# A change to a kernel

A Trainium2 kernel in Tile for eight cores. Each change is traced through the code before it is run; then its result is given, and at the end why.

## The inputs

From the reference program:

~~~python
kernel_name = 'mk_flamingo_gated_d1_seqx_r4_3ae2ac'
~~~

The reference program's inputs, by name, type and shape, before any split over the cores:

~~~text
x: bfloat16 [8, 512, 256]
ctx_1024: bfloat16 [8, 512, 256]
g_xattn: bfloat16 [1]
g_ffn: bfloat16 [1]
L0_xattn_Wq: bfloat16 [256, 256]
L0_xattn_bq: bfloat16 [256]
L0_xattn_Wk: bfloat16 [256, 256]
L0_xattn_bk: bfloat16 [256]
L0_xattn_Wv: bfloat16 [256, 256]
L0_xattn_bv: bfloat16 [256]
L0_xattn_Wo: bfloat16 [256, 256]
L0_xattn_bo: bfloat16 [256]
L0_ffn_clip_x: bfloat16 [1]
L0_ffn_clip_down: bfloat16 [1]
L0_ffn_w_gate: bfloat16 [704, 256]
L0_ffn_w_up: bfloat16 [704, 256]
L0_ffn_w_down: bfloat16 [256, 704]
~~~

## The kernel

This version passes the check below.

~~~python
import contextlib
import ml_dtypes
import numpy as np
import concourse.bass as bass
import concourse.tile as tile
from concourse import mybir
from concourse.libnrt import CoreAddress, get_dma_mask_from_physical, logical_to_physical_core_id
F32 = mybir.dt.float32
BF16 = mybir.dt.bfloat16
F16 = mybir.dt.float16
I8 = mybir.dt.int8
ALU = mybir.AluOpType
ACT = mybir.ActivationFunctionType
AX = mybir.AxisListType
ENG = mybir.EngineType
MAGIC = 12582912.0
C16 = 1536.0
ALL = ("core_a", "core_b", "hbm")
GRP = [list(range(8))]
def input_shard_spec():
    return {"x": (None, ALL, None), "ctx_1024": (None, ALL, None)}
def kernel(tc, ins, outs):
    nc = tc.nc
    out = outs[0]
    x, ctx = ins["x"], ins["ctx_1024"]
    V, S, G, T = nc.vector, nc.scalar, nc.gpsimd, nc.tensor
    cm = np.zeros((128, 132), np.float32)
    p = np.arange(128)
    cm[:, :128] = np.eye(128)
    cm[:, 128] = (p % 32) < 16
    cm[:, 129] = (p % 32) >= 16
    cm[:, 130] = -cm[:, 129]
    cdram = nc.inline_tensor(cm)
    bdram = nc.inline_tensor(np.eye(128).astype(ml_dtypes.bfloat16))
    es = contextlib.ExitStack()
    with es:
        cp = es.enter_context(tc.sbuf_pool(name="const", bufs=1))
        wp = es.enter_context(tc.sbuf_pool(name="work", bufs=1))
        ps = es.enter_context(tc.psum_pool(name="ps", bufs=1))
        psc_ctx = tc.psum_pool(name="psc", bufs=1)
        psc = psc_ctx.__enter__()
        cx = cp.tile([128, 4, 256], BF16, name="cx")
        xt = cp.tile([128, 4, 256], BF16, name="xt")
        identb = cp.tile([128, 128], BF16, name="identb")
        cst = cp.tile([128, 132], F32, name="cst")
        w_sb = {n: cp.tile([128, 2, 256], BF16, name="w" + n) for n in ("Wq", "Wk", "Wv", "Wo")}
        def ld_w(eng, n):
            eng.dma_start(out=w_sb[n][:], in_=ins["L0_xattn_" + n][:, :].rearrange("(c p) n -> p c n", p=128))
        nc.sync.dma_start(out=cx[:], in_=ctx[:, :, :].flatten().rearrange("(t p d) -> p t d", p=128, d=256))
        nc.scalar.dma_start(out=identb[:], in_=bdram[:])
        ld_w(nc.sync, "Wk")
        nc.sync.dma_start(out=xt[:], in_=x[:, :, :].flatten().rearrange("(t p d) -> p t d", p=128, d=256))
        nc.sync.dma_start(out=cst[:], in_=cdram[:])
        ld_w(nc.sync, "Wq")
        ld_w(nc.sync, "Wv")
        wgu = cp.tile([128, 2, 6, 256], BF16, name="wgu")
        wd = cp.tile([128, 2, 704], BF16, name="wd")
        for i, n in enumerate(("L0_ffn_w_gate", "L0_ffn_w_up")):
            nc.sync.dma_start(out=wgu[:, i, 0:5, :], in_=ins[n][0:640, :].rearrange("(c p) d -> p c d", p=128))
            nc.sync.dma_start(out=wgu[0:64, i, 5, :], in_=ins[n][640:704, :])
        nc.sync.dma_start(out=wd[:], in_=ins["L0_ffn_w_down"][:, :].rearrange("(c p) i -> p c i", p=128))
        ld_w(nc.sync, "Wo")
        bq3 = cp.tile([1, 2, 256], BF16, name="bq3")
        nc.scalar.dma_start(out=bq3[:, 1, :], in_=ins["L0_xattn_bk"][:].unsqueeze(0))
        nc.scalar.dma_start(out=bq3[:, 0, :], in_=ins["L0_xattn_bq"][:].unsqueeze(0))
        bo = cp.tile([128, 256], BF16, name="bo")
        bvb = cp.tile([128, 256], BF16, name="bvb")
        sc4 = cp.tile([128, 4], BF16, name="sc4")
        identf = cst[:, :128]
        identh = cp.tile([128, 128], F16, name="identh")
        one1 = cp.tile([1, 128], BF16, name="one1")
        tbf = cp.tile([128, 256], F32, name="tbf")
        tbh = cp.tile([128, 2, 256], F16, name="tbh")
        th512 = cp.tile([128, 1], F32, name="th512")
        ones16 = cp.tile([128, 1], F16, name="ones16")
        negc = cp.tile([128, 1], F32, name="negc")
        mhalf = cp.tile([128, 4], F32, name="mhalf")
        c16 = cp.tile([128, 1], F32, name="c16")
        dummy = cp.tile([128, 1], F32, name="dummy")
        Qbd = wp.tile([128, 4, 8, 4, 64], F16, name="Qbd")
        wkd = cp.tile([128, 2, 16, 2, 16], BF16, name="wkd")
        wqd = cp.tile([128, 2, 16, 2, 16], BF16, name="wqd")
        bqkd = cp.tile([1, 2, 16, 2, 16], BF16, name="bqkd")
        bqkf = cp.tile([128, 2, 4], F32, name="bqkf")
        front = wp.tile([128, 8192], F16, name="front", tag="E3")
        mKA = front[:, 0:1024].rearrange("p (i k q b) -> p i k q b", i=16, k=2, q=4)
        mKB = front[:, 1024:2048].rearrange("p (i k q b) -> p i k q b", i=16, k=2, q=4)
        xnT = front[:, 2048:4096].rearrange("p (a c t) -> p a c t", a=2, c=2)
        mV = front[0:64, 4096:6144].rearrange("p (b d) -> p b d", b=8)
        KA = wp.tile([128, 8, 16, 2, 4, 8], F16, name="KA")
        KB = wp.tile([128, 8, 16, 2, 4, 8], F16, name="KB")
        Vs = wp.tile([128, 4, 8, 256], F16, name="Vs")
        def dup_w(dst, n, eng):
            for d in range(2):
                eng.tensor_copy(out=dst[:, :, :, d, :], in_=w_sb[n][:].rearrange("p c (h d) -> p c h d", d=16))
        with tc.manual_schedule(engines={ENG.PE, ENG.Activation, ENG.DVE, ENG.Pool}):
            wz = cp.tile([128, 512], BF16, name="wz")
            def warm(n, tag="m"):
                pw = (ps if tag == "m" else psc).tile([128, 512], F32, name="pw", tag=tag, bufs=4 if tag == "m" else 2)
                for _ in range(n):
                    T.matmul(pw[:], lhsT=wz[:, 0:128], rhs=wz[:], start=True, stop=True)
            V.memset(wz[:], 0.0)
            G.memset(negc[:], -3.0)
            G.memset(one1[:], 1.0)
            G.memset(ones16[:], 1.0)
            S.activation(out=dummy[:], in_=negc[:], func=ACT.Exp)
            V.memset(Qbd[:, 0:3], 0.0)
            nc.gpsimd.dma_start(out=bvb[:], in_=ins["L0_xattn_bv"][:].partition_broadcast(128))
            for i, n in enumerate(("g_xattn", "g_ffn", "L0_ffn_clip_x", "L0_ffn_clip_down")):
                nc.gpsimd.dma_start(out=sc4[:, i:i + 1], in_=ins[n][:].partition_broadcast(128))
            nc.gpsimd.dma_start(out=bo[:], in_=ins["L0_xattn_bo"][:].partition_broadcast(128))
            G.memset(mhalf[:], -0.5)
            G.memset(Qbd[:, 3], 0.0)
            G.memset(c16[:], C16)
            warm(7)
            cT = wp.tile([128, 2, 512], BF16, name="cT")
            ptc = []
            for dc in range(2):
                pt = ps.tile([128, 512], BF16, name="ptc", tag="m", bufs=4)
                for t in range(4):
                    T.transpose(pt[:, t * 128:(t + 1) * 128], cx[:, t, dc * 128:(dc + 1) * 128], identb[:])
                ptc.append(pt)
            dup_w(wkd, "Wk", V)
            S.copy(out=cT[:, 0], in_=ptc[0][:])
            V.tensor_copy(out=cT[:, 1], in_=ptc[1][:])
            for d in range(2):
                V.tensor_copy(out=bqkd[:, :, :, d, :], in_=bq3[:, 0:2].rearrange("p c (h d) -> p c h d", d=16))
            pb0 = psc.tile([128, 2, 4], F32, name="pb0", tag="sc", bufs=2)
            for i in range(2):
                for qd in range(4):
                    T.matmul(pb0[:, i, qd:qd + 1], lhsT=bqkd[:, i, qd * 4:qd * 4 + 4].rearrange("p a b c -> p (a b c)"), rhs=one1[:, 0:1], start=True, stop=True)
            V.tensor_copy(out=bqkf[:], in_=pb0[:])
            st1 = wp.tile([128, 4, 6], F32, name="st1")
            mv = wp.tile([128, 4, 2], F32, name="mv1")
            ve1 = wp.tile([128, 4], F32, name="ve1")
            rs = wp.tile([128, 4], F32, name="rs1")
            for t in range(4):
                V.bn_stats(out=st1[:, t, :], in_=xt[:, t, :])
            for t in range(4):
                V.bn_aggr(out=mv[:, t, :], in_=st1[:, t, :])
            V.tensor_scalar(out=ve1[:], in0=mv[:, :, 1], scalar1=1e-5, scalar2=None, op0=ALU.add)
            for t in range(4):
                G.tensor_tensor(out=rs[:, t:t + 1], in0=ve1[:, t:t + 1], in1=mhalf[:, t:t + 1], op=ALU.pow)
            bqs = cp.tile([128, 4], F32, name="bqs")
            for qd in range(4):
                pk = ps.tile([128, 8, 2, 2, 16], F32, name="pk", tag="m", bufs=4)
                for dc in range(2):
                    T.matmul(pk[:], lhsT=wkd[:, dc, qd * 4:qd * 4 + 4].rearrange("p a b c -> p (a b c)"), rhs=cT[:, dc, :], start=dc == 0, stop=dc == 1)
                for kp, m_ in enumerate((mKA, mKB)):
                    S.activation(out=m_[:, :, :, qd, :].rearrange("p i k b -> p b k i"), in_=pk[:, :, kp], func=ACT.Identity, bias=bqkf[:, 1, qd:qd + 1])
            V.tensor_scalar(out=bqs[:], in0=bqkf[:, 0, :], scalar1=0.25, scalar2=None, op0=ALU.mult)
            ccm = tc.collective(replica_groups=GRP, shared_outs=[KA[:], KB[:], Vs[:]], sems=3)
            cc = ccm.__enter__()
            flat = "p r i k q b -> p r (i k q b)"
            for K_, m_, sem in ((KA, mKA, cc.sems[0]), (KB, mKB, cc.sems[1])):
                inc = cc.remote_dma_broadcast_einops(K_[:].rearrange(flat), m_.rearrange("p i k q b -> p (i k q b)"), remote_sem=sem, repeat="R p f -> S p R f")
                cc.wait_inc(sem, inc, acquire=[K_[:]])
            xn = wp.tile([128, 4, 256], F32, name="xn")
            for t in range(4):
                V.tensor_scalar(out=xn[:, t, :], in0=xt[:, t, :], scalar1=mv[:, t, 0:1], scalar2=rs[:, t:t + 1],
                                op0=ALU.subtract, op1=ALU.mult)
            dup_w(wqd, "Wq", G)
            warm(3)
            pts = [ps.tile([128, 512], F32, name="pt", tag="m", bufs=4) for dc in range(2)]
            for t in range(4):
                for dc in range(2):
                    T.transpose(pts[dc][:, t * 128:(t + 1) * 128], xn[:, t, dc * 128:(dc + 1) * 128], identf)
            for dc in range(2):
                S.copy(out=xnT[:, 0, dc, :], in_=pts[dc][:])
                V.tensor_tensor(out=xnT[:, 1, dc, :], in0=pts[dc][:], in1=xnT[:, 0, dc, :], op=ALU.subtract)
            warm(2)
            V.tensor_copy(out=identh[:], in_=identf)
            th = cp.tile([128, 4], F32, name="th")
            S.activation(out=th[:, 0:2], in_=sc4[:, 0:2], func=ACT.Tanh)
            S.activation(out=th[:, 2:4], in_=sc4[:, 2:4], func=ACT.Tanh, scale=0.5)
            pqs = []
            for qd in range(4):
                pq = ps.tile([128, 512], F32, name="pq", tag="m", bufs=4)
                n = 0
                for hl in range(2):
                    for dc in range(2):
                        T.matmul(pq[:], lhsT=wqd[:, dc, qd * 4:qd * 4 + 4].rearrange("p a b c -> p (a b c)"), rhs=xnT[:, hl, dc, :], start=n == 0, stop=n == 3)
                        n += 1
                pqs.append(pq)
            def q1(qd):
                qh = front[:, 6144 + 512 * (qd % 2):6656 + 512 * (qd % 2)]
                tq_ = wp.tile([128, 512], F32, name="qt", tag="qf", bufs=2)
                S.activation(out=qh, in_=pqs[qd][:], func=ACT.Identity, scale=0.25, bias=bqs[:, qd:qd + 1])
                G.tensor_scalar(out=tq_[:], in0=qh, scalar1=cst[:, 130:131], scalar2=bqs[:, qd:qd + 1], op0=ALU.mult, op1=ALU.add)
                return tq_
            def q2(qd, tq_):
                qs = front[:, 7168 + 512 * (qd % 2):7680 + 512 * (qd % 2)]
                V.scalar_tensor_tensor(out=qs, in0=pqs[qd][:], scalar=0.25, in1=tq_[:], op0=ALU.mult, op1=ALU.add)
                for hh in range(4):
                    o = Qbd[32 * hh:32 * hh + 32, qd, :, hh, :]
                    i_ = qs[32 * hh:32 * hh + 32, :].rearrange("p (b q) -> p b q", b=8)
                    if hh == 3:
                        S.copy(out=o, in_=i_)
                    else:
                        (G if hh == 2 else V).tensor_copy(out=o, in_=i_)
            t0_ = q1(0)
            t1_ = q1(1)
            q2(0, t0_)
            t0_ = q1(2)
            q2(1, t1_)
            t1_ = q1(3)
            q2(2, t0_)
            q2(3, t1_)
            def vproj(i):
                pv = ps.tile([128, 256], F32, name="pv", tag="m", bufs=4)
                for dc in range(2):
                    T.matmul(pv[:], lhsT=cT[:, dc, i * 128:i * 128 + 128], rhs=w_sb["Wv"][:, dc, :], start=dc == 0, stop=dc == 1)
                for j in range(2):
                    V.tensor_tensor(out=mV[:, 2 * i + j, :], in0=pv[64 * j:64 * j + 64, :], in1=bvb[64 * j:64 * j + 64, :], op=ALU.add)
            def vsend():
                inc = 0
                for kc in range(4):
                    inc += cc.remote_dma_broadcast_einops(Vs[:, kc].rearrange("p b d -> p (b d)"), mV[kc * 16:kc * 16 + 16].rearrange("p b d -> p (b d)"),
                                                          remote_sem=cc.sems[2], repeat="R p f -> S (R p) f")
                cc.wait_inc(cc.sems[2], inc, acquire=[Vs[:]])
                ccm.__exit__(None, None, None)
            par = cp.tile([128, 2], F32, name="par")
            V.tensor_scalar(out=par[:], in0=cst[:, 128:130], scalar1=1.0 / 512, scalar2=None, op0=ALU.mult)
            V.tensor_scalar(out=th512[:], in0=th[:, 0:1], scalar1=512.0, scalar2=None, op0=ALU.mult)
            sg = cp.tile([128, 2], F32, name="sg")
            V.tensor_scalar(out=sg[:], in0=th[:, 2:4], scalar1=1.0, scalar2=0.5 / 127.0, op0=ALU.add, op1=ALU.mult)
            idx_ = cp.tile([128, 128], F32, name="idx_")
            idh_ = cp.tile([128, 128], F32, name="idh_")
            V.tensor_scalar(out=idx_[:], in0=identf, scalar1=sg[:, 0:1], scalar2=-1.0, op0=ALU.mult, op1=ALU.mult)
            V.tensor_scalar(out=idh_[:], in0=identf, scalar1=sg[:, 1:2], scalar2=None, op0=ALU.mult)
            def kview(kc, qd, b):
                return (KA, KB)[kc // 2][:, :, :, kc % 2, qd, b].rearrange("p r i -> p (r i)")
            E = [wp.tile([128, 8, 1024], F16, name=f"E{kc}") for kc in range(4)]
            rr = wp.tile([128, 4, 64], F32, name="rr")
            rb = wp.tile([128, 4, 1, 64], F16, name="rb")
            am = wp.tile([128, 14], F32, name="am")
            ainv = wp.tile([128, 14], F32, name="ainv")
            pS = {}
            def scores(s):
                kc, b = divmod(s, 8)
                pe = psc.tile([128, 1024], F32, name="pe", tag="sc", bufs=2)
                for qd in range(4):
                    if s == 0:
                        warm(4 if qd < 2 else 3)
                    T.matmul(pe[:, qd * 256:(qd + 1) * 256], lhsT=kview(kc, qd, b),
                             rhs=Qbd[:, qd, b].rearrange("p a q -> p (a q)"), start=True, stop=True)
                w = 512 if s == 31 else 1024
                for o in range(0, 1024, w):
                    S.activation(out=E[kc][:, b, o:o + w], in_=pe[:, o:o + w], func=ACT.Exp, bias=negc[:])
            def pre(eng, kc, b):
                pp = wp.tile([128, 1024], F16, name="pp", bufs=2)
                eng.tensor_tensor(out=pp[:], in0=E[kc][:, b], in1=E[kc][:, b + 1], op=ALU.add)
                return pp[:]
            def sums(kc, src, first=False, last=False):
                if first:
                    pS[kc] = ps.tile([128, 64], F32, name="pS", tag="m", bufs=4)
                for g in range(16):
                    T.matmul(pS[kc][:], lhsT=identh[:], rhs=src[:, g * 64:(g + 1) * 64], start=first and g == 0, stop=last and g == 15)
            po2 = {}
            def av(kc, b):
                if b // 2 not in po2:
                    po2[b // 2] = ps.tile([128, 2, 2, 2, 64], F32, name="po", tag="m", bufs=4)
                po = po2[b // 2]
                for half in range(2):
                    for j in range(4):
                        hp = half * 4 + j
                        T.matmul(po[32 * j:32 * j + 32, half, :, b % 2, :], lhsT=Vs[:, kc, b, 32 * hp:32 * hp + 32],
                                 rhs=E[kc][:, b, hp * 128:hp * 128 + 128],
                                 start=kc == 0 and b % 2 == 0 and half == 0,
                                 stop=kc == 3 and b % 2 == 1 and half == 1, tile_position=(0, 32 * j))
            def recips(kc):
                V.reciprocal(out=rr[:, kc], in_=pS[kc][:])
                V.tensor_scalar(out=rb[:, kc, 0, :], in0=rr[:, kc], scalar1=th512[:], scalar2=None, op0=ALU.mult)
            def mult(eng, kc, b):
                ev = E[kc][:, b].rearrange("p (g q) -> p g q", q=64)
                eng.tensor_tensor(out=ev, in0=ev, in1=rb[:, kc].to_broadcast([128, 16, 64]), op=ALU.mult)
            okh = wp.tile([128, 4, 64], F16, name="okh")
            cnt = wp.tile([128, 2], F16, name="cnt")
            okn = wp.tile([1, 1], mybir.dt.int32, name="okn")
            def guard(k0, k1):
                V.tensor_scalar(out=okh[:, k0:k1], in0=rr[:, k0:k1], scalar1=1.0 / 6.0e4, scalar2=None, op0=ALU.is_ge)
                V.scalar_tensor_tensor(out=okh[:, k0:k1], in0=rr[:, k0:k1], scalar=50.0, in1=okh[:, k0:k1], op0=ALU.is_le, op1=ALU.mult,
                                       accum_out=cnt[:, k0 // 3:k0 // 3 + 1])
            def wquant(i, c):
                if i < 2:
                    tq = wp.tile([128, 256], F16, name="tq", bufs=2)
                    src, sc = wgu[:, i, c, :], ainv[:, i * 6 + c:i * 6 + c + 1]
                else:
                    tq = wp.tile([128, 704], F16, name="tq2")
                    src, sc = wd[:, c, :], ainv[:, 12 + c:13 + c]
                G.tensor_scalar(out=tq[:], in0=src, scalar1=sc, scalar2=C16, op0=ALU.mult, op1=ALU.add)
                G.tensor_scalar(out=src, in0=tq[:], scalar1=1.0, scalar2=-C16, op0=ALU.mult, op1=ALU.add)
            def bias_prep():
                G.tensor_scalar(out=tbf[:], in0=bo[:], scalar1=th[:, 0:1], scalar2=0.0, op0=ALU.mult, op1=ALU.add)
                G.tensor_copy(out=tbh[:, 0, :], in_=tbf[:])
                G.tensor_tensor(out=tbh[:, 1, :], in0=tbf[:], in1=tbh[:, 0, :], op=ALU.subtract)
            wjobs = [(i, c) for i in range(2) for c in range(6)] + [(2, 0), (2, 1)]
            pend = {}
            EARLY = {18: (0, 0), 20: (0, 2), 23: (1, 0), 26: (1, 2), 28: (2, 0), 31: (2, 2)}
            G.memset(wgu[64:128, :, 5, :], 0.0)
            for s in range(32):
                kc, b = divmod(s, 8)
                scores(s)
                if s < 4:
                    vproj(s)
                if b in (5, 6):
                    sums(kc, pend[kc, 2 * b - 10], first=b == 5)
                elif kc and b == 0:
                    sums(kc - 1, pend[kc - 1, 4])
                elif kc and b == 1:
                    sums(kc - 1, pend[kc - 1, 6], last=True)
                if s in (0, 5, 12):
                    i0, i1, w_ = {0: (0, 6, wgu[:, 0]), 5: (6, 12, wgu[:, 1]), 12: (12, 14, wd[:])}[s]
                    V.tensor_reduce(out=am[:, i0:i1], in_=w_, axis=AX.X, op=ALU.max, apply_absolute_value=True)
                    V.tensor_scalar(out=am[:, i0:i1], in0=am[:, i0:i1], scalar1=1e-30, scalar2=1.0 / 127.0, op0=ALU.max, op1=ALU.mult)
                    V.reciprocal(out=ainv[:, i0:i1], in_=am[:, i0:i1])
                if kc and b == 0:
                    pend[kc - 1, 6] = pre(V, kc - 1, 6)
                if b == 4:
                    pend[kc, 2] = pre(V, kc, 2)
                if b == 6:
                    pend[kc, 4] = pre(V, kc, 4)
                if kc and b == 2:
                    recips(kc - 1)
                if 10 <= s < 18:
                    mult(V, 0, s - 10)
                elif 18 <= s < 24:
                    mult(V, 1, s - 18)
                elif 26 <= s < 32:
                    mult(V, 2, s - 26)
                if s == 29:
                    guard(0, 3)
                if s in EARLY:
                    kc_, b_ = EARLY[s]
                    av(kc_, b_)
                    av(kc_, b_ + 1)
                if s == 0:
                    bias_prep()
                if s == 4:
                    vsend()
                if b == 2:
                    pend[kc, 0] = pre(G, kc, 0)
                elif s in (19, 21):
                    mult(G, 1, 6 + (s == 21))
                elif s in (27, 29):
                    mult(G, 2, 6 + (s == 29))
                elif wjobs and s >= 3:
                    wquant(*wjobs.pop(0))
            assert not wjobs, wjobs
            wguT = wp.tile([128, 2, 2, 640], BF16, name="wguT")
            wmix = wp.tile([128, 2, 2, 64], BF16, name="wmix")
            wdT = wp.tile([128, 6, 256], BF16, name="wdT")
            def wguT_make(i):
                for dc in range(2):
                    pt = ps1.tile([128, 1024], BF16, name="ptw", tag="s1", bufs=4)
                    for c in range(6):
                        T.transpose(pt[:, c * 128:(c + 1) * 128], wgu[:, i, c, dc * 128:(dc + 1) * 128], identb[:])
                    (V.tensor_copy if dc else S.copy)(out=wguT[:, i, dc], in_=pt[:, 0:640])
                    (V.tensor_copy if dc else S.copy)(out=wmix[:, dc, i], in_=pt[:, 640:704])
            def wdT_make(ic):
                n = 128 if ic < 5 else 64
                pt = ps.tile([128, 256], BF16, name="ptd", tag="m", bufs=4)
                for c in range(2):
                    T.transpose(pt[:n, c * 128:(c + 1) * 128], wd[:, c, ic * 128:ic * 128 + n], identb[:])
                S.copy(out=wdT[:n, ic, :], in_=pt[:n, :])
            sums(3, pend[3, 4])
            sums(3, E[3][:, 6])
            sums(3, E[3][:, 7], last=True)
            recips(3)
            guard(3, 4)
            mult(V, 3, 0)
            mult(G, 3, 2)
            rest = [(kc, b) for b in range(4, 8) for kc in range(3)]
            for a_ in rest:
                av(*a_)
            pf = psc.tile([1, 1], F32, name="pf", tag="sc", bufs=2)
            for i in range(2):
                T.matmul(pf[:], lhsT=cnt[:, i:i + 1], rhs=ones16[:], start=i == 0, stop=i == 1)
            S.copy(out=okn[:], in_=pf[:])
            mult(V, 3, 1)
            NB = 3
            warm(3, "sc")
            OT = wp.tile([128, 2, 4, 2, 128], F16, name="OT")
            O32 = wp.tile([128, 4, 2, 128], F32, name="O32")
            xc = wp.tile([128, 4, 256], F32, name="xc")
            x1 = xc
            xn2 = wp.tile([128, 4, 256], F32, name="xn2", tag="xn")
            mxr = wp.tile([128, 4], F32, name="mxr")
            mx4 = wp.tile([128, 4], F32, name="mx4")
            st2 = wp.tile([128, 4, 6], F32, name="st2")
            mv2 = wp.tile([128, 4, 2], F32, name="mv2")
            ve2 = wp.tile([128, 4], F32, name="ve2")
            rs2 = wp.tile([128, 4], F32, name="rs2")
            py = {}
            px2 = {}
            def exact_softmax():
                mx5 = wp.tile([128, 5, 64], F32, name="mx5", tag="cT")
                mxp = mx5[:, 4]
                sd = xn2
                def rescore(kc, b):
                    pe = psc.tile([128, 1024], F32, name="pe", tag="sc", bufs=2)
                    for qd in range(4):
                        T.matmul(pe[:, qd * 256:(qd + 1) * 256],
                                 lhsT=(KA, KB)[kc // 2][:, :, :, kc % 2, qd, bass.ds(b, 1)].rearrange("p r i o -> p (r i o)"),
                                 rhs=Qbd[:, qd, bass.ds(b, 1)].rearrange("p o a q -> p (o a q)"), start=True, stop=True)
                    return pe
                V.memset(mx5[:], -3.0e38)
                with tc.For_i(0, 16, hint_engines=()) as i_:
                        b = i_ % 8
                        for kc in range(4):
                            pe = rescore(kc, b)
                            V.tensor_reduce(out=mxp, in_=pe[:].rearrange("p (g q) -> p q g", q=64), axis=AX.X, op=ALU.max)
                            V.tensor_tensor(out=mx5[:, kc], in0=mx5[:, kc], in1=mxp, op=ALU.max)
                            V.tensor_tensor(out=sd[:].rearrange("p t (g q) -> p (t g) q", q=64), in0=pe[:].rearrange("p (g q) -> p g q", q=64),
                                            in1=mx5[:, kc].unsqueeze(1).to_broadcast([128, 16, 64]), op=ALU.subtract)
                            S.activation(out=E[kc][:, bass.ds(b, 1)].rearrange("p o f -> p (o f)"), in_=sd[:].rearrange("p t d -> p (t d)"), func=ACT.Exp)
                for kc in range(4):
                    V.tensor_reduce(out=mxp, in_=E[kc][:].rearrange("p b (g q) -> p q b g", q=64), axis=AX.XY, op=ALU.add)
                    V.reciprocal(out=rr[:, kc], in_=mxp)
                    V.tensor_scalar(out=rb[:, kc, 0, :], in0=rr[:, kc], scalar1=th512[:], scalar2=None, op0=ALU.mult)
                    nb = 8 if kc < 3 else NB
                    e_ = E[kc][:, 0:nb].rearrange("p b (g q) -> p (b g) q", q=64)
                    V.tensor_tensor(out=e_, in0=e_, in1=rb[:, kc].to_broadcast([128, nb * 16, 64]), op=ALU.mult)
                osb = KA[:].rearrange("p r i k q b -> p (r i k q b)").bitcast(F32)[:, 0:2048].rearrange("p (b h r q) -> p b h r q", b=8, h=2, r=2)
                with tc.For_i(0, 8, hint_engines=()) as b:
                    pd = psc.tile([128, 2, 512], F32, name="pe", tag="sc", bufs=2)
                    for half in range(2):
                        for kc in range(3):
                            T.matmul(pd[:, half, :], lhsT=Vs[:, kc, bass.ds(b, 1), half * 128:half * 128 + 128].rearrange("p o d -> p (o d)"),
                                     rhs=E[kc][:, bass.ds(b, 1), half * 512:half * 512 + 512].rearrange("p o f -> p (o f)"), start=kc == 0, stop=kc == 2)
                        for j in range(4):
                            V.tensor_copy(out=osb[32 * j:32 * j + 32, bass.ds(b, 1), half].rearrange("p o r q -> p (o r q)"), in_=pd[32 * j:32 * j + 32, half, j * 128:j * 128 + 128])
                for bp in range(4):
                    for half in range(2):
                        V.tensor_copy(out=po2[bp][:, half].rearrange("p r b q -> p b r q"), in_=osb[:, 2 * bp:2 * bp + 2, half])
            flag = nc.values_load(okn[:])
            with tc.If(flag < 128 * 256):
                exact_softmax()
            psc_ctx.__exit__(None, None, None)
            ps1 = es.enter_context(tc.psum_pool(name="ps1", bufs=1, reuse_waits="tile"))
            def o_sel0(bp):
                S.activation(out=O32[:, bp], in_=po2[bp][:, :, 0].rearrange("p h b q -> p h (b q)"), func=ACT.Copy, scale=par[:, 0:1])
            def o_sel1(bp):
                V.scalar_tensor_tensor(out=O32[:, bp], in0=po2[bp][:, :, 1].rearrange("p h b q -> p h (b q)"), scalar=par[:, 1:2],
                                       in1=O32[:, bp], op0=ALU.mult, op1=ALU.add)
            def o_hi(bp):
                S.copy(out=OT[:, 0, bp], in_=O32[:, bp])
            def o_lo(eng, bp):
                eng.tensor_tensor(out=OT[:, 1, bp], in0=O32[:, bp], in1=OT[:, 0, bp], op=ALU.subtract)
            def wo_pre(bp):
                py[bp] = ps1.tile([128, 256], F32, name="py", tag="s1", bufs=4)[:]
                T.matmul(py[bp], lhsT=identb[:], rhs=xt[:, bp, :], start=True, stop=False)
                for hl in range(2):
                    T.matmul(py[bp], lhsT=identh[:], rhs=tbh[:, hl, :], start=False, stop=False)
            def wo(bp, hl):
                for half in range(2):
                    T.matmul(py[bp], lhsT=OT[:, hl, bp, half, :], rhs=w_sb["Wo"][:, half, :], start=False, stop=hl + half == 2)
            def bn(t):
                V.bn_stats(out=st2[:, t, :], in_=py[t])
            def aggr(t):
                V.bn_aggr(out=mv2[:, t, :], in_=st2[:, t, :])
                V.tensor_scalar(out=ve2[:, t:t + 1], in0=mv2[:, t, 1:2], scalar1=1e-5, scalar2=None, op0=ALU.add)
                G.tensor_tensor(out=rs2[:, t:t + 1], in0=ve2[:, t:t + 1], in1=mhalf[:, t:t + 1], op=ALU.pow)
                S.activation(out=xc[:, t, :], in_=py[t], func=ACT.Identity, scale=-1.0, bias=mv2[:, t, 0:1])
            def ln2b(t):
                V.tensor_reduce(out=mxr[:, t:t + 1], in_=xc[:, t, :], axis=AX.X, op=ALU.max, apply_absolute_value=True)
            def ln2c(t):
                G.tensor_scalar(out=xn2[:, t, :], in0=xc[:, t, :], scalar1=rs2[:, t:t + 1], scalar2=0.0, op0=ALU.mult, op1=ALU.add)
                for dc in range(2):
                    if t == 0:
                        px2[dc] = ps.tile([128, 512], F32, name="px2", tag="m", bufs=4)
                    T.transpose(px2[dc][:, t * 128:(t + 1) * 128], xn2[:, t, dc * 128:(dc + 1) * 128], identf)
            def av2(bp):
                av(3, 2 * bp)
                av(3, 2 * bp + 1)
            mult(V, 3, 3)
            mult(V, 3, 4)
            mult(V, 3, 5)
            mult(G, 3, 7)
            av2(0)
            av2(1)
            o_sel0(0)
            o_sel0(1)
            o_sel1(0)
            mult(V, 3, 6)
            wo_pre(0)
            wo_pre(1)
            av2(2)
            o_hi(0)
            o_lo(G, 0)
            o_sel0(2)
            o_sel1(1)
            av2(3)
            o_hi(1)
            o_lo(G, 1)
            o_sel0(3)
            o_sel1(2)
            wo_pre(2)
            wo(0, 0)
            wo_pre(3)
            wo(0, 1)
            o_hi(2)
            o_sel1(3)
            o_lo(V, 2)
            o_hi(3)
            wo(1, 0)
            wo(1, 1)
            bn(0)
            o_lo(V, 3)
            aggr(0)
            wo(2, 0)
            wo(2, 1)
            bn(1)
            aggr(1)
            wo(3, 0)
            wo(3, 1)
            bn(2)
            ln2b(0)
            aggr(2)
            ln2c(0)
            bn(3)
            ln2b(1)
            aggr(3)
            ln2c(1)
            ln2b(2)
            ln2b(3)
            V.scalar_tensor_tensor(out=mx4[:], in0=mxr[:], scalar=1e-30, in1=rs2[:], op0=ALU.max, op1=ALU.mult)
            wguT_make(0)
            def allmax(part, n, nm):
                g8 = wp.tile([128, 8, n], F32, name="g8" + nm)
                with tc.collective(replica_groups=GRP, shared_outs=[g8[:]], sems=1) as cc:
                    (recv,) = cc.sems
                    inc = cc.remote_dma_broadcast_einops(g8[:], part, remote_sem=recv, repeat="R p f -> S p R f")
                    if nm == "x":
                        during_x()
                    cc.wait_inc(recv, inc, acquire=[g8[:]])
                m1 = wp.tile([128, 1], F32, name="m1" + nm)
                V.tensor_reduce(out=m1[:], in_=g8[:].rearrange("p r f -> p (r f)"), axis=AX.X, op=ALU.max)
                pm = ps.tile([128, 128], F32, name="pm" + nm, tag="m", bufs=4)
                T.matmul(pm[:], lhsT=m1[:].to_broadcast([128, 128]), rhs=(idx_ if nm == "x" else idh_)[:], start=True, stop=True)
                m2 = wp.tile([128, 1], F32, name="m2" + nm)
                V.tensor_reduce(out=m2[:], in_=pm[:], axis=AX.X, op=ALU.min if nm == "x" else ALU.max)
                return m2
            def during_x():
                ln2c(2)
                ln2c(3)
                wguT_make(1)
                S.activation(out=dummy[:], in_=negc[:], func=ACT.Silu)
                warm(2)
            sx = allmax(mx4[:], 4, "x")
            for t in range(4):
                G.tensor_scalar(out=xc[:, t, :], in0=xc[:, t, :], scalar1=-1.0, scalar2=mv2[:, t, 0:1], op0=ALU.mult, op1=ALU.add)
            eva = wp.tile([128, 4, 8, 256], BF16, name="eva", tag="KA")
            ev = [eva[:, t] for t in range(4)]
            isx = wp.tile([128, 1], F32, name="isx")
            V.reciprocal(out=isx[:], in_=sx[:])
            xq = [wp.tile([128, 512], F16, name=f"xq{dc}") for dc in range(2)]
            xq8 = wp.tile([128, 2, 512], I8, name="xq8", tag="E0")
            warm(4)
            V.tensor_scalar(out=xq8[:, 0], in0=px2[0][:], scalar1=isx[:], scalar2=None, op0=ALU.mult)
            S.activation(out=xq8[:, 1], in_=px2[1][:], func=ACT.Copy, scale=isx[:])
            for dc in range(2):
                V.tensor_copy(out=xq[dc][:], in_=xq8[:, dc])
            sgu = wp.tile([128, 12], F32, name="sgu")
            V.tensor_scalar(out=sgu[:], in0=am[:, 0:12], scalar1=sx[:], scalar2=-1.0, op0=ALU.mult, op1=ALU.mult)
            h = wp.tile([128, 6, 512], F32, name="h", tag="E1")
            hm = wp.tile([128, 6], F32, name="hm")
            G.memset(hm[:], 1e-30)
            G.memset(h[64:128, 5, :], 0.0)
            swdB = wp.tile([128, 256], F32, name="swdB")
            sl = wp.tile([128, 6, 512], F32, name="sl", tag="E2")
            us = wp.tile([128, 2, 512], F32, name="us", tag="E3")
            def hmax(k):
                m = 128 if k < 5 else 64
                V.tensor_reduce(out=hm[:m, k:k + 1], in_=h[:m, k, :], axis=AX.X, op=ALU.max, apply_absolute_value=True)
            for ic in (5, 0, 1, 2, 3, 4):
                pl, tg = (ps1, "s1") if ic % 2 == 0 else (ps, "m")
                pg = [pl.tile([128, 512], F32, name="pg", tag=tg, bufs=4)[:] for _ in range(2 if ic < 5 else 1)]
                for i in range(len(pg)):
                    for dc in range(2):
                        w_ = wguT[:, i, dc, ic * 128:ic * 128 + 128] if ic < 5 else wmix[:, dc].rearrange("p i c -> p (i c)")
                        T.matmul(pg[i], lhsT=w_, rhs=xq[dc][:], start=dc == 0, stop=dc == 1)
                n = 128 if ic < 5 else 64
                up = pg[1] if ic < 5 else pg[0][64:128]
                S.activation(out=sl[:n, ic], in_=pg[0][:n, :], func=ACT.Silu, scale=sgu[:n, ic:ic + 1])
                if ic in (0, 2):
                    S.activation(out=us[:, ic // 2], in_=up, func=ACT.Copy, scale=sgu[:, 6 + ic:7 + ic])
                    G.tensor_tensor(out=h[:, ic, :], in0=us[:, ic // 2], in1=sl[:, ic], op=ALU.mult)
                else:
                    V.scalar_tensor_tensor(out=h[:n, ic, :], in0=up, scalar=sgu[:n, 6 + ic:7 + ic], in1=sl[:n, ic],
                                           op0=ALU.mult, op1=ALU.mult)
                for k in {5: (5,), 1: (0, 1), 3: (2, 3), 4: (4,)}.get(ic, ()):
                    hmax(k)
            pb = ps.tile([128, 256], F32, name="pb", tag="m", bufs=4)
            for c in range(2):
                T.matmul(pb[:, c * 128:(c + 1) * 128], lhsT=am[:, 12 + c:13 + c].to_broadcast([128, 128]), rhs=identf, start=True, stop=True)
            V.tensor_scalar(out=swdB[:], in0=pb[:], scalar1=th[:, 1:2], scalar2=None, op0=ALU.mult)
            for ic in range(6):
                wdT_make(ic)
            warm(5)
            sh = allmax(hm[:], 6, "h")
            warm(3)
            ish = wp.tile([128, 1], F32, name="ish")
            V.reciprocal(out=ish[:], in_=sh[:])
            mine = [wp.tile([128, 256], BF16, name=f"mine{t}", tag=("tq2", "cT", "xq0", "xq1")[t]) for t in range(4)]
            hqa = wp.tile([128, 4, 6, 128], F16, name="hqa", tag="E2")
            hq8 = wp.tile([128, 4, 6, 128], I8, name="hq8", tag="E3")
            def q8(eng, t, i0=0, i1=6):
                hv = h[:, i0:i1, t * 128:(t + 1) * 128]
                if eng is S:
                    S.activation(out=hq8[:, t, i0:i1], in_=hv, func=ACT.Copy, scale=ish[:])
                else:
                    eng.tensor_scalar(out=hq8[:, t, i0:i1], in0=hv, scalar1=ish[:], scalar2=None, op0=ALU.mult)
            def c8(eng, t, i0=0, i1=6):
                (S.copy if eng is S else eng.tensor_copy)(out=hqa[:, t, i0:i1], in_=hq8[:, t, i0:i1])
            def ffn2(t):
                pds[t] = pd = ps.tile([128, 256], F32, name="pd", tag="m", bufs=4)
                for ic in range(6):
                    n = 128 if ic < 5 else 64
                    T.matmul(pd[:], lhsT=hqa[:n, t, ic, :], rhs=wdT[:n, ic, :], start=ic == 0, stop=ic == 5)
            def fin(t, pd):
                td = wp.tile([128, 256], F32, name="td", bufs=2)
                V.scalar_tensor_tensor(out=td[:], in0=pd[:], scalar=sh[:], in1=swdB[:], op0=ALU.mult, op1=ALU.mult)
                V.tensor_tensor(out=mine[t][:], in0=td[:], in1=x1[:, t, :], op=ALU.add)
            pds = {}
            q8(V, 0, 0, 3)
            q8(S, 0, 3, 6)
            c8(V, 0, 0, 3)
            c8(V, 0, 3, 6)
            ffn2(0)
            q8(S, 1)
            q8(S, 3)
            q8(V, 2)
            c8(G, 1)
            ffn2(1)
            fin(0, pds[0])
            c8(V, 2)
            c8(S, 3)
            ffn2(2)
            fin(1, pds[1])
            ffn2(3)
            fin(2, pds[2])
            fin(3, pds[3])
        with tc.manual_schedule(engines={ENG.Pool}):
            with tc.collective(replica_groups=GRP, shared_outs=[eva[:]], sems=4) as cc:
                for arm in tc.SwitchCoreId([ENG.Pool, ENG.SP, ENG.Activation], n=128):
                    rank = arm.logical % 8
                    phys = [logical_to_physical_core_id(arm.logical - rank + r, arm.node_id_4) for r in range(8)]
                    root = CoreAddress.from_physical(phys[0])
                    if rank:
                        mask = get_dma_mask_from_physical(int(arm) % 128, phys[0])
                        for t in range(4):
                            cc.remote_dma(ev[t][:, rank, :], mine[t][:], remote_sem=cc.sems[t], pid=root.pnc, routing_id=root.rid, dma_engine_mask=mask)
                    if not rank:
                        cc.wait_entry_barrier(synchronizes=[eva[:]])
                        inc = sum(bin(get_dma_mask_from_physical(phys[r], phys[0])).count("1") for r in range(1, 8))
                        for t in range(4):
                            for c in range(2):
                                nc.gpsimd.dma_start(out=out[2 * t + c, 0:64, :], in_=mine[t][64 * c:64 * c + 64, :])
                        for t in range(4):
                            cc.wait_inc(cc.sems[t], inc, acquire=[ev[t]])
                        ov = out[:, :, :].rearrange("(t c) (r q) d -> c t q r d", c=2, r=8)
                        for t in range(4):
                            for c in range(2):
                                eng = nc.sync if c else nc.scalar
                                eng.dma_start(out=ov[c, t][:, 1:8, :], in_=ev[t][64 * c:64 * c + 64, 1:8, :])
~~~

## The check

Each version is built for the chip and then run in the instruction-level simulator with its race detector on. The run must end, and the outputs must be finite and agree with the reference within bounds. A version can fail by a data race, a semaphore race, a deadlock, NaN or inf, wrong values, a read of memory that it has not written, or a refusal by the build. The simulator fills memory that was never written with NaN and refuses most reads of bytes that still belong to an earlier tile. Tile gives a tile its slot at its first write; tiles of one tag take their slots in the order in which the code first writes them, while other ready work may be reordered; a deadlock over slots is found when the kernel is built. The race detector takes semaphore waits and drains, with what follows from them, as order. Queue order serves between TensorE's matmuls and transposes, except in the row-tile case below; on another engine it does not order a compute instruction's write after an earlier compute instruction's read, whatever the distance. It also counts as data races, when nothing orders them, two engines on one PSUM bank and 32-partition quadrant, reads included; two matmuls from different row tiles of one tiling mode into one bank and quadrant; and two Pool instructions in which different Q7 cores both read or both write the same 16 partitions, the cores being counted from each operand's start partition. A wait on an engine's compute instruction covers its earlier compute instructions. Most reads of SBUF or PSUM bytes last written under another tensor's name are refused, padding included.

## Change 1, to the kernel above

~~~diff
--- before.py
+++ after.py
@@ -350,13 +350,12 @@
             wguT = wp.tile([128, 2, 2, 640], BF16, name="wguT")
             wmix = wp.tile([128, 2, 2, 64], BF16, name="wmix")
             wdT = wp.tile([128, 6, 256], BF16, name="wdT")
-            def wguT_make(i):
-                for dc in range(2):
-                    pt = ps1.tile([128, 1024], BF16, name="ptw", tag="s1", bufs=4)
-                    for c in range(6):
-                        T.transpose(pt[:, c * 128:(c + 1) * 128], wgu[:, i, c, dc * 128:(dc + 1) * 128], identb[:])
-                    (V.tensor_copy if dc else S.copy)(out=wguT[:, i, dc], in_=pt[:, 0:640])
-                    (V.tensor_copy if dc else S.copy)(out=wmix[:, dc, i], in_=pt[:, 640:704])
+            def wguT_pe(i, pt, dc):
+                for c in range(6):
+                    T.transpose(pt[:, c * 128:(c + 1) * 128], wgu[:, i, c, dc * 128:(dc + 1) * 128], identb[:])
+            def wguT_cp(cp_, i, pt, dc):
+                cp_(out=wguT[:, i, dc], in_=pt[:, 0:640])
+                cp_(out=wmix[:, dc, i], in_=pt[:, 640:704])
             def wdT_make(ic):
                 n = 128 if ic < 5 else 64
                 pt = ps.tile([128, 256], BF16, name="ptd", tag="m", bufs=4)
@@ -379,7 +378,9 @@
             S.copy(out=okn[:], in_=pf[:])
             mult(V, 3, 1)
             NB = 3
-            warm(3, "sc")
+            pw0 = psc.tile([128, 2, 1024], BF16, name="pw0", tag="sc", bufs=2)
+            for dc in range(2):
+                wguT_pe(0, pw0[:, dc], dc)
             OT = wp.tile([128, 2, 4, 2, 128], F16, name="OT")
             O32 = wp.tile([128, 4, 2, 128], F32, name="O32")
             xc = wp.tile([128, 4, 256], F32, name="xc")
@@ -393,12 +394,13 @@
             rs2 = wp.tile([128, 4], F32, name="rs2")
             py = {}
             px2 = {}
+            pfb = psc.tile([128, 1024], F32, name="pfb", tag="sc", bufs=2)
             def exact_softmax():
                 mx5 = wp.tile([128, 5, 64], F32, name="mx5", tag="cT")
                 mxp = mx5[:, 4]
                 sd = xn2
                 def rescore(kc, b):
-                    pe = psc.tile([128, 1024], F32, name="pe", tag="sc", bufs=2)
+                    pe = pfb
                     for qd in range(4):
                         T.matmul(pe[:, qd * 256:(qd + 1) * 256],
                                  lhsT=(KA, KB)[kc // 2][:, :, :, kc % 2, qd, bass.ds(b, 1)].rearrange("p r i o -> p (r i o)"),
@@ -423,7 +425,7 @@
                     V.tensor_tensor(out=e_, in0=e_, in1=rb[:, kc].to_broadcast([128, nb * 16, 64]), op=ALU.mult)
                 osb = KA[:].rearrange("p r i k q b -> p (r i k q b)").bitcast(F32)[:, 0:2048].rearrange("p (b h r q) -> p b h r q", b=8, h=2, r=2)
                 with tc.For_i(0, 8, hint_engines=()) as b:
-                    pd = psc.tile([128, 2, 512], F32, name="pe", tag="sc", bufs=2)
+                    pd = pfb[:].rearrange("p (h f) -> p h f", h=2)
                     for half in range(2):
                         for kc in range(3):
                             T.matmul(pd[:, half, :], lhsT=Vs[:, kc, bass.ds(b, 1), half * 128:half * 128 + 128].rearrange("p o d -> p (o d)"),
@@ -436,6 +438,8 @@
             flag = nc.values_load(okn[:])
             with tc.If(flag < 128 * 256):
                 exact_softmax()
+            for dc in range(2):
+                wguT_cp(S.copy, 0, pw0[:, dc], dc)
             psc_ctx.__exit__(None, None, None)
             ps1 = es.enter_context(tc.psum_pool(name="ps1", bufs=1, reuse_waits="tile"))
             def o_sel0(bp):
@@ -514,6 +518,10 @@
             aggr(1)
             wo(3, 0)
             wo(3, 1)
+            pw1 = [ps1.tile([128, 1024], BF16, name="ptw", tag="s1", bufs=4) for _ in range(2)]
+            wguT_pe(1, pw1[0], 0)
+            wguT_pe(1, pw1[1], 1)
+            warm(3)
             bn(2)
             ln2b(0)
             aggr(2)
@@ -524,8 +532,9 @@
             ln2c(1)
             ln2b(2)
             ln2b(3)
+            wguT_cp(S.copy, 1, pw1[0], 0)
             V.scalar_tensor_tensor(out=mx4[:], in0=mxr[:], scalar=1e-30, in1=rs2[:], op0=ALU.max, op1=ALU.mult)
-            wguT_make(0)
+            wguT_cp(V.tensor_copy, 1, pw1[1], 1)
             def allmax(part, n, nm):
                 g8 = wp.tile([128, 8, n], F32, name="g8" + nm)
                 with tc.collective(replica_groups=GRP, shared_outs=[g8[:]], sems=1) as cc:
@@ -544,7 +553,6 @@
             def during_x():
                 ln2c(2)
                 ln2c(3)
-                wguT_make(1)
                 S.activation(out=dummy[:], in_=negc[:], func=ACT.Silu)
                 warm(2)
             sx = allmax(mx4[:], 4, "x")
~~~

### Trace

1. Hunks in order.
   - H1: `wguT_make` is split into `wguT_pe` (six PE transposes) and `wguT_cp` (two copies).
   - H2: `warm(3, "sc")` gives way to `pw0`, [128,2,1024] BF16 in psc tag "sc", filled by twelve transposes of `wgu[:, 0]`.
   - H3: `pfb`, [128,1024] F32 in "sc", is named before `exact_softmax`; `rescore` uses it.
   - H4: `pd` becomes a view of `pfb`.
   - H5: after the If, ACT copies `pw0` to `wguT[:, 0]` and `wmix[:, :, 0]`.
   - H6: after `wo(3, 1)`, two `ptw` tiles in ps1 "s1", twelve transposes of `wgu[:, 1]`, and `warm(3)` in ps "m".
   - H7: copies of `pw1` on ACT and DVE replace `wguT_make(0)`.
   - H8: `wguT_make(1)` leaves `during_x`.

2. H1 and H2, shapes. `pw0` holds 2 × 1024 × 2 B = 4096 B per partition, two banks, the same size as `pe` (1024 × 4 B). `pw0[:, dc]` starts at byte 0 or 2048, so each dc has one whole bank. For c = 0 the output is columns 0..127, for c = 5 columns 640..767, ending at byte 1536. The copies read 0:640 and 640:704, all written. Columns 768..1023 are neither written nor read. The output is bf16, like `wgu` and `identb`. Each transpose has unit step and an even count, the form in which the Trainium skill's PSUM page says every element lands at its own address.

3. Does `pw0` read finished `wgu[:, 0]`? Writers are the loading DMAs, `G.memset(wgu[64:128, :, 5, :], 0.0)` before the loop, and `wquant`. The jobs pop at s = 3..9 (seven) and 11..17 (seven); s = 10 is a `pre(G, ...)` slot. That is 14 of 14 by s = 17, and `assert not wjobs` precedes. Job (0,5) also covers the zeroed lower half, which quantises to zero. Tile adds the Pool-to-PE wait for the read. No later line writes `wgu`. The operand is complete.

4. Slots of "sc" (two slots). Scores alternate: s = 30 in one slot, s = 31 in the other. `pf` needs the s = 30 release, its Exp on ACT. `pw0` needs the s = 31 release, two Exp halves on ACT, both issued earlier. `pfb` is next in first-write order and takes the slot of `pf`, whose last reader `S.copy(out=okn[:], in_=pf[:])` comes before the If. `pw0` keeps its slot until H5. Can anything need a third slot? Inside `exact_softmax` the former `pe` and `pd` tiles are gone; only `pfb` is used. No cycle.

5. Does the removed `warm(3, "sc")` take a needed wait with it? It wrote its own junk tile `pw` that nobody read. Its matmuls ordered nothing for others, and `pw0` now carries the wait on the s = 31 slot itself.

6. Are the open `po2` accumulations disturbed? They sit in ps tag "m", four other banks. A transpose clears bits only in its own bank, so the partial sums of kc = 0..2 stand. The row-tile hazard is absent too: the av matmuls use `tile_position=(0, 32 * j)`, column tiles, in other banks.

7. H3 and H4, `pfb` in the fallback. Trip i_ = 0, kc = 0: four matmuls with `start=True` fill columns 0..1023, then DVE reads for the max and the subtract. kc = 1 rewrites the same tile, a write after read across PE and DVE that Tile tracks. Trip 7, kc = 3 and trip 15 behave alike, and the back edge is a full barrier. In the second loop `pd[:, half, :]` is 512 F32, one bank per half, `start=kc == 0`, then four DVE copies of partitions 32j. The next b overwrites after the barrier. Values are those of separate tiles.

8. `pfb` is named outside the If but first written inside a loop within it. Does that refuse? `xn2` has the same life: its `tile()` is above `exact_softmax`, and `sd = xn2` gets its first write inside the same For. It differs in that `xn2` is used again after the If. How the release of a tile confined to a branch is placed is not in the printed lines. If the branch is skipped, nothing reads `pfb`.

9. H5. ACT copies `pw0` after the If. Writers are the PE transposes, a tracked read after write on the bank. ACT may read bf16 from PSUM and writes SBUF. `wguT` and `wmix` have tags of their own, so the earlier first write displaces nothing. Both S.copy pairs precede `psc_ctx.__exit__`. Then `py[0]`..`py[3]` take the four former psc banks, waiting per tile. `wo_pre(0)` on PE may wait for the H5 copies on ACT, and those wait for transposes already ahead on PE. `av2(0)` and `av2(1)` stand before `wo_pre(0)`, and `o_sel0(0)` stands behind the copies on ACT. Every edge points forward.

10. H6, slots of "s1" (four). py0..py3 fill them. `pw1[0]` needs py0 free: its readers are `bn(0)` and the ACT activation in `aggr(0)`, both written earlier. `pw1[1]` needs py1: `bn(1)` and `aggr(1)`, also earlier. Do those need a later PE instruction? `aggr(1)` depends on DVE `bn_aggr` and on py1, finished by `wo(1, 1)`. No. Py2 and py3 are closed groups in separate banks, and are still read by `bn(2)`, `bn(3)` undisturbed.

11. `warm(3)` in "m": the tiles before it are po2[0..3], whose last readers are `o_sel0(bp)` and `o_sel1(bp)`, all issued before `wo(3, 0)`. `pw` takes the first freed slot, px2[0] and px2[1] the next two, the `pw` of `during_x` the fourth, and `pmx` reuses the junk `pw`. px2 is alive until `xq8`; `warm(4)` and later take the slots left. Two slots always rotate, so nothing waits for ever.

12. H7 and H8. `pw1[0]` goes through ACT to `wguT[:, 1, 0]` and `wmix[:, 0, 1]`; `pw1[1]` through DVE to `wguT[:, 1, 1]` and `wmix[:, 1, 1]`. With H5, which covers i = 0 and dc = 0, 1, all four slices of each are written before the gate matmuls. The two copies touch separate banks, so ACT and DVE do not meet. The pg tiles for ic = 0, 2, 4 need six s1 tiles: the first four follow py2, py3, pw1[0] and pw1[1], all read by then. ACT reaches the copy after `aggr(3)`, whose inputs come from DVE and from closed py3. In `during_x` the remaining lines use px2 and m tiles only.

13. Weighing. No ordering, slot count or value fault appeared. The riskiest new access is the ACT read of `pw0` beyond the If, closed by `pfb` taking the slot of `pf` and by the copies standing before `psc_ctx.__exit__`. The residual doubt is the builder's treatment of `pfb`, a tile that lives only inside the branch. The forecast is a pass.

Verdict before the run: it passes the check (chance of passing: 83 in 100).

### Result

The version passed the check.

## Why change 1 passed

A near version deadlocked:

~~~text
concourse.bass_interp.DeadlockException: Deadlock detected!
Tile pe_1238 (needed by I-1228, BassTileConditionalBlock from kernel.py::438) is waiting for a slot of tag 'sc' of pool 'psc' (bufs=2); only 1 of that tag's slots is held (by pw0_1198), but this control-flow block can't start until as many are free as its body uses.
If the tiles on a line above must be live at the same time, raise bufs= for their tag or give some of them another tag.
Core 0, ins I-1320, InstTensorCopy from kernel.py::357 deadlocked waiting for instruction I-1228, BassTileConditionalBlock from kernel.py::438 to start in instruction I-1320
[cut]
~~~

From that version to this one:

~~~diff
--- before.py
+++ after.py
@@ -395,4 +395,5 @@
             py = {}
             px2 = {}
+            pfb = psc.tile([128, 1024], F32, name="pfb", tag="sc", bufs=2)
             def exact_softmax():
                 mx5 = wp.tile([128, 5, 64], F32, name="mx5", tag="cT")
@@ -400,5 +401,5 @@
                 sd = xn2
                 def rescore(kc, b):
-                    pe = psc.tile([128, 1024], F32, name="pe", tag="sc", bufs=2)
+                    pe = pfb
                     for qd in range(4):
                         T.matmul(pe[:, qd * 256:(qd + 1) * 256],
@@ -425,5 +426,5 @@
                 osb = KA[:].rearrange("p r i k q b -> p (r i k q b)").bitcast(F32)[:, 0:2048].rearrange("p (b h r q) -> p b h r q", b=8, h=2, r=2)
                 with tc.For_i(0, 8, hint_engines=()) as b:
-                    pd = psc.tile([128, 2, 512], F32, name="pe", tag="sc", bufs=2)
+                    pd = pfb[:].rearrange("p (h f) -> p h f", h=2)
                     for half in range(2):
                         for kc in range(3):
~~~

The riskiest point is `pw0`. It takes a slot of tag "sc" (`bufs=2`) before the If and is read after it by `wguT_cp(S.copy, 0, pw0[:, dc], dc)`, so one slot stays occupied across `with tc.If(flag < 128 * 256):`.

The deciding rule comes from the message, not a skill page: a control-flow block "can't start until as many are free as its body uses". In the near version `rescore` and `pd` each called `psc.tile` with `bufs=2`. The message says tile pe_1238, needed by I-1228, waits for a slot while `pw0_1198` holds one. Copy I-1320 waits for I-1228 to start, and `pw0` frees its slot only after the copies; I-1320 comes from line 357, which by the numbering of the first hunk is the first copy in `wguT_cp`. That closes the cycle while building, so no program results.

Here `pe = pfb` and `pd = pfb[:].rearrange(...)` leave one "sc" tile in the body, and one slot, that of `pf`, is free. In the original kernel the body also used both slots, but the `pw` of `warm(3, "sc")` and `pf` had no reader after the If, so both slots could free.

On a chip. No chip run of this version is shown, and a pass in the simulator leaves that open.

The trace in hindsight. The forecast was right. Step 4 decided it: `pw0` holds one slot until H5, `pfb` takes the slot of `pf`, and the former `pe` and `pd` tiles are gone, so no third slot is wanted. The trace did not state that this block needs all its body's "sc" slots free before it starts, which is why a branch that uses both slots would have failed. Step 8 left open how a tile confined to a branch is released, since those lines are not printed; the pass settles that the builder accepts `pfb`. The recount holds: 14 quantising jobs in s = 3..9 and 11..17, 4096 B for `pw0`, four "s1" slots.

To carry over. When a PSUM tile that the branch body does not use is kept alive across a Tile If, and the body's own tiles of that tag hold no slot yet, count the slots of its tag that the branch body uses and check that this many are free besides the held one before the block starts.
